# A change to a kernel

A Trainium2 kernel in raw Bass. Each change is traced through the code before it is run; then its result is given, and at the end why.

## The inputs

From the reference program:

~~~python
kernel_name = 'mk_sandwich_d1_jaxref_r8_802bb1'
~~~

The reference program's inputs, by name, type and shape:

~~~text
L0_attn_x: float32 [16, 512, 128]
L0_attn_in_proj_w: float32 [128, 512]
L0_attn_conv_w: float32 [256, 4]
L0_attn_conv_b: float32 [256]
L0_attn_x_proj_w: float32 [256, 40]
L0_attn_dt_proj_w: float32 [8, 256]
L0_attn_dt_proj_b: float32 [256]
L0_attn_A_log: float32 [256, 16]
L0_attn_D_param: float32 [256]
L0_attn_out_proj_w: float32 [256, 128]
L0_ffn_wqkv: float32 [2, 128, 1536]
L0_ffn_q_scale: float32 [2, 64]
L0_ffn_k_scale: float32 [2, 64]
L0_ffn_wo: float32 [2, 512, 128]
L0_ffn_ln_g: float32 [2, 128]
L0_ffn_ln_b: float32 [2, 128]
L0_ffn_w1: float32 [2, 128, 682]
L0_ffn_b1: float32 [2, 682]
L0_ffn_w2: float32 [2, 341, 128]
L0_ffn_b2: float32 [2, 128]
~~~

## The kernel

This version passes the check below. Parts that the changes do not touch are left out, as marked.

~~~python
from contextlib import ExitStack
import numpy as np
import concourse.bass as bass
from concourse import mybir
F32 = mybir.dt.float32
BF16 = mybir.dt.bfloat16
I32 = mybir.dt.int32
ALU = mybir.AluOpType
ACT = mybir.ActivationFunctionType
AX = mybir.AxisListType.X
B, T, D = 16, 512, 128
P = 128
# ... lines 13 to 18 stand in the diff
HID = 341
HCH = [(0, 128), (128, 128), (256, HID - 256)]
EPS = 1e-5
NEG = -1.0e30
# ... lines 23 to 42 stand in the diff
        self.sem, self.per, self.step = sem, per, step
    def __call__(self, b, i=0):
        return self.sem, (b * self.per + i + 1) * self.step
class Engine:
    def __init__(self, e):
        self.e, self.seen, self.table = e, {}, None
    def wait_ge(self, sem, value):
        if self.seen.get(sem.num, 0) < value:
            self.seen[sem.num] = value
            self.e.wait_ge(sem, value)
    def use_table(self, name):
        if self.table != name:
            self.table = name
            self.e.preload_act_table_set(name)
def weave(word, **streams):
    for part in word.split():
# ... lines 59 to 63 left out
def build(nc, a, out):
    with ExitStack() as ctx:
        def sb(name, shape, dt=F32):
            return ctx.enter_context(nc.sbuf_tensor(name, shape, dt))
        def sig(name, per, step=1):
            return Signal(ctx.enter_context(nc.semaphore(name)), per, step)
        mb = [ctx.enter_context(nc.psum_tensor(f"f_bank{n}", [P, T], F32)) for n in range(4)]
        lb = [ctx.enter_context(nc.psum_tensor(f"b_bank{n}", [P, T], F32)) for n in range(4)]
# ... lines 72 to 87 stand in the diff
        wo = sb("wo", [P, DEPTH, NC, D])
        ln_g = sb("ln_g", [P, DEPTH])
        ln_b = sb("ln_b", [P, DEPTH])
        w1 = sb("w1", [P, DEPTH, 2 * HID])
# ... lines 92 to 111 stand in the diff
            def __init__(self, n, banks, qr, kr, q_t, sq, m1, m2):
                self.banks = banks
                self.h_t = sb(f"h_t{n}", [P, T])
# ... lines 115 to 130 stand in the diff
                self.squared, self.summed = s("squared", 8), s("summed", 8)
                self.v_copied = s("v_copied", 4)
                self.rotated, self.added, self.last_added = s("rotated", 8), s("added", 7), s("last_added", 1)
                self.k_norm_step, self.q_norm_step = s("k_norm_step", 12), s("q_norm_step", 13)
                self.k_normed = s("k_normed", 4)
                self.qk_turned, self.qk_copied = s("qk_turned", 8), s("qk_copied", 8)
                self.v_shifted = [s("v_shifted_up", 1, 16), s("v_shifted_down", 1, 16)]
                self.scored, self.peaked, self.biased = s("scored", 8), s("peaked", 8), s("biased", 8)
                self.weighed, self.p_turned = s("weighed", 8), s("p_turned", 8)
                self.p_copied, self.p_copied_act = s("p_copied", 6), s("p_copied_act", 2)
                self.valued, self.inverted, self.o_done = s("valued", 8), s("inverted", 8), s("o_done", 8)
                self.o_turned, self.o_copied = s("o_turned", 4), s("o_copied", 4)
                self.wo_done, self.x_added = s("wo_done", 1), s("x_added", 1)
            def p_ready(self, b, hd):
                if hd % 4 == 3:
                    return self.p_copied_act(b, hd // 4)
                return self.p_copied(b, hd - hd // 4)
        class Norm:
            def __init__(self, n, per):
# ... lines 150 to 153 left out
                self.stats = sig(f"stats{n}", per)
                self.aggregated = sig(f"aggregated{n}", per)
# ... lines 156 to 163 stand in the diff
        nf, nb_, ne = Norm("_front", 2), Norm("_back", 3), Norm("_enter", 1)
        rot = big["kr1"][:, 0:2, :].rearrange("p c (a t d) -> p (c a) t d", a=2, t=NT)
        q_flat = big["q_t1"][:, :, :].rearrange("p c n -> p (c n)")
        n_pad = NCONV - 1 + T
# ... lines 168 to 184 stand in the diff
        e_turned, e_copied = sig("e_turned", 1), sig("e_copied", 1)
# ... lines 186 to 200 stand in the diff
        f_shifted, f_left, f_right = sig("f_shifted", 2), sig("f_left", 2), sig("f_right", 2)
        f_normed, f_turned, f_copied = sig("f_normed", 2), sig("f_turned", 2), sig("f_copied", 2)
# ... lines 203 to 205 left out
        w_loaded, tables_loaded = sig("w_loaded", 1, 16), sig("tables_loaded", 1, 16)
        a_exp, tables_made = sig("a_exp", 1), sig("tables_made", 1)
# ... lines 208 to 224 stand in the diff
            (w1[:, :, :], a["L0_ffn_w1"].rearrange("l p n -> p l n")),
# ... lines 226 to 230 left out
        for l in range(DEPTH):
            more_loads.append((wo[:, l, :, :], a["L0_ffn_wo"][l, :, :].rearrange("(c p) n -> p c n", p=P)))
            for c, (c0, n) in enumerate(HCH):
                more_loads.append((w2[0:n, l, c, :], a["L0_ffn_w2"][l, c0:c0 + n, :]))
# ... lines 235 to 247 stand in the diff
                op = e.bn_stats(w.stat[:, t, :], src(t))
            op.then_inc(w.stats.sem, 1)
        def dve_norm_scale(E, e, w, b, i):
# ... lines 251 to 255 left out
            e.tensor_scalar(w.ve[:, :], w.mv[:, :, 1], EPS, None, ALU.add).then_inc(w.eps_added.sem, 1)
# ... lines 257 to 264 left out
        def pe_turn(e, bank, src):
# ... lines 266 to 276 stand in the diff
            dve_norm_stats(e, ne, b, 0, lambda t: x_in[:, t, :])
# ... lines 278 to 280 left out
            if b > 1:
                E.wait_ge(*wb.x_added(b - 2))
# ... lines 283 to 286 left out
            for h in range(NH2):
                E.wait_ge(*tap_made(b, h))
                for k in range(NCONV - 1):
                    if k:
                        E.wait_ge(*conv_step(b, 3 * h + k - 1))
# ... lines 292 to 313 stand in the diff
                E.wait_ge(*dt_log(b, h))
                E.wait_ge(*dt_clipped(b, h))
                e.tensor_tensor(dt[:, h, :], dt[:, h, :], dt_abs[:, h, :], ALU.add).then_inc(dt_made.sem, 1)
# ... lines 317 to 325 stand in the diff
            yield
            E.wait_ge(*e_copied(b))
            for i, bank in enumerate((B1, B0, B1, B0)):
                if i > 1:
                    E.wait_ge(*tap_made(b, i - 2))
                e.matmul(bank[:, :], w_in[:, i * P:(i + 1) * P], xn_t, start=True,
                         stop=True).then_inc(in_projected.sem, 1)
# ... lines 333 to 349 stand in the diff
            yield
            for h, bank in enumerate((B1, B0)):
# ... lines 352 to 354 left out
                e.activation(cv[:, h, :], bank[:, :], ACT.Identity, bias=conv_b[:, h:h + 1],
# ... lines 356 to 363 stand in the diff
            for h in range(NH2):
                E.wait_ge(*conv_step(b, 3 * h + 2))
# ... lines 366 to 378 stand in the diff
                e.activation(dt_abs[:, h, :], bank[:, :], ACT.Abs, bias=dt_b[:, h:h + 1]).then_inc(dt_size.sem, 1)
                yield
            E.use_table(EXP_LN)
            for h in range(NH2):
                E.wait_ge(*dt_size(b, h))
                e.activation(dt_abs[:, h, :], dt_abs[:, h, :], ACT.Exp, scale=-1.0).then_inc(dt_exp.sem, 1)
            for h in range(NH2):
                E.wait_ge(*dt_exp(b, h))
# ... lines 387 to 484 stand in the diff
            yield
            dve_norm_scale(E, e, nf, b, 1)
# ... lines 487 to 489 left out
            dve_normalise(E, e, nf, b, 1, lambda t: x2_next[:, t, :],
                          lambda t: x1_next[:, t, :]).then_inc(x2_made.sem, 1)
# ... lines 492 to 512 stand in the diff
            E.wait_ge(*y_normed(b))
# ... lines 514 to 516 left out
            e.tensor_tensor(x1_next[:, :, :], m_ln[:, :, :], x_in[:, :, :], ALU.add).then_inc(x1_made.sem, 1)
# ... lines 518 to 523 left out
        RING = (1, 2, 3, 1, 2, 3, 1, 2)
        TURNED_IN = (0, 0, 0, 0, 1, 2, 0, 3)
        def pe_attention(E, e, b, w, l, x):
            L0, L1, L2, L3 = w.banks
            def project(t, part):
                if part == 2:
                    i, bank = (2, 5, 7, 9)[t], L0
# ... lines 531 to 534 left out
                else:
                    k = t if part else 4 + t
                    bank = w.banks[RING[k]]
                    if k > 2:
                        E.wait_ge(*w.rotated(b, k - 3))
# ... lines 540 to 546 stand in the diff
                elif t < 3:
# ... lines 548 to 554 left out
                elif n == 6:
# ... lines 556 to 562 stand in the diff
            E.wait_ge(*w.h_copied(b))
            if w is wb and b < B - 1:
                E.wait_ge(*du_made(b + 1, 1))
# ... lines 566 to 578 left out
            for i in range(HEADS + 2):
                if i < HEADS:
                    hd, bank = i, (L0, L1)[i % 2]
# ... lines 582 to 629 left out
        def act_attention(E, e, b, w, l):
            L0, L1, L2, L3 = w.banks
# ... lines 632 to 634 left out
            e.activation(w.h_t[DH:, 1:T], L0[DH:, 0:T - 1], ACT.Copy).then_inc(w.h_copied.sem, 1)
            yield
            if w is wb and b < B - 1:
                E.wait_ge(*du_made(b + 1, 1))
            def square(k):
# ... lines 640 to 642 left out
                e.activation(w.sq[:, k % 2, :], w.banks[RING[k]][:, :], ACT.Square).then_inc(w.squared.sem, 1)
            def value(t):
                E.wait_ge(*w.projected(b, (2, 5, 7, 9)[t]))
                e.activation(w.v[:, t, :, 0:DH], heads(L0[:, :]), ACT.Copy).then_inc(w.v_copied.sem, 1)
            def channel_major(n):
# ... lines 648 to 653 stand in the diff
                             (value, 2), (square, 5), (value, 3), (square, 6), (channel_major, 0), (channel_major, 1),
# ... lines 655 to 660 left out
            for i in range(HEADS + 1):
                if i < HEADS:
                    hd, bank = i, (L0, L1)[i % 2]
# ... lines 664 to 682 left out
        def dve_attention(E, e, b, w, l, x):
# ... lines 684 to 714 left out
            def rotate(t, part, norms=()):
                k = t if part else 4 + t
                bank = w.banks[RING[k]]
                E.wait_ge(*w.squared(b, k))
                e.tensor_reduce(w.ss[:, part, t, :], heads(w.sq[:, t % 2, :]), AX, ALU.add).then_inc(w.summed.sem, 1)
# ... lines 720 to 728 left out
                e.tensor_tensor(halves(w.m2[:, t % 2, :]), halves(bank[:, :])[:, :, ::-1, :], table[1],
                                ALU.mult).then_inc(w.rotated.sem, 1)
# ... lines 731 to 738 stand in the diff
            for t in range(NT):
                yield from rotate(t, 1)
# ... lines 741 to 747 left out
            for i in range(HEADS + 2):
                if i < HEADS:
                    hd, bank = i, (L0, L1)[i % 2]
# ... lines 751 to 760 left out
                if 0 <= hd < HEADS and hd % 4 != 3:
# ... lines 762 to 764 left out
                    e.tensor_copy(w.p_t[:, hd % 2, :], L2[:, :]).then_inc(w.p_copied.sem, 1)
                    yield
                if i > 1:
                    hd = i - 2
                    E.wait_ge(*w.valued(b, hd))
                    e.reciprocal(w.rd[:, hd, :], ot[:, :, DH]).then_inc(w.inverted.sem, 1)
                    yield
                    E.wait_ge(*w.inverted(b, hd))
                    e.tensor_tensor(w.o[:, :, hd * DH:(hd + 1) * DH], ot[:, :, 0:DH],
                                    w.rd[:, hd, :].unsqueeze(2).to_broadcast([P, NT, DH]),
                                    ALU.mult).then_inc(w.o_done.sem, 1)
                    yield
            E.wait_ge(*w.wo_done(b))
            e.tensor_tensor(x[:, :, :], x[:, :, :], tm(L3), ALU.add).then_inc(w.x_added.sem, 1)
            yield
        def pool_attention(E, e, b, w):
# ... lines 781 to 787 stand in the diff
                E.wait_ge(*w.added(b, t))
                e.tensor_tensor(heads(w.kr[:, t, :]), heads(w.kr[:, t, :]),
                                w.rn[:, 1, t, :].unsqueeze(2).to_broadcast([P, HEADS, DH]),
                                ALU.mult).then_inc(w.k_normed.sem, 1)
# ... lines 792 to 805 left out
        def sp_attention(E, e, b, w):
            E.wait_ge(*w.v_copied(b, 3))
            e.dma_start(w.vs[0:WIN, 1:NT, :, :], w.v[WIN:, 0:NT - 1, :, :]).then_inc(w.v_shifted[0].sem, 16)
            yield
            e.dma_start(w.vs[WIN:, :, :, :], w.v[0:WIN, :, :, :]).then_inc(w.v_shifted[1].sem, 16)
            yield
        def pe_feed_forward(E, e, b, l):
# ... lines 813 to 816 left out
            e.matmul(sh[:, 1:, :], shift[:, 1, :], xa[:, 0:NT - 1, DH:], start=False, stop=True,
                     skip_group_check=True).then_inc(f_shifted.sem, 1)
            yield
            E.wait_ge(*f_normed(b, l))
            pe_turn(e, L1, lambda n: h2[:, n, :]).then_inc(f_turned.sem, 1)
            yield
            E.wait_ge(*f_copied(b, l))
            for c, (c0, n) in enumerate(HCH):
# ... lines 825 to 833 left out
                e.matmul(L0[0:n, :], w1[:, l, c0:c0 + n], h2_t, start=True, stop=True).then_inc(a_projected.sem, 1)
                yield
# ... lines 836 to 844 stand in the diff
            L0, L1 = lb[0], lb[1]
            sh = L0[:, 0:NT * DH].rearrange("p (t d) -> p t d", t=NT)
# ... lines 847 to 849 left out
            e.activation(h2[:, :, DH:], sh, ACT.Copy).then_inc(f_right.sem, 1)
            yield
            E.wait_ge(*f_turned(b, l))
            e.activation(h2_t, L1[:, :], ACT.Identity, bias=ln_b[:, l:l + 1],
                         scale=ln_g[:, l:l + 1]).then_inc(f_copied.sem, 1)
# ... lines 855 to 863 left out
        def dve_feed_forward(E, e, b, l):
            L0, L1 = lb[0], lb[1]
# ... lines 866 to 939 left out
        def sp_first(E, e):
            for dst, src in first_loads:
                e.dma_start(dst, src, allow_slow_non_contiguous=True).then_inc(w_loaded.sem, 16)
        def sp_tables(E, e):
            for dst, src in more_loads:
                e.dma_start(dst, src, allow_slow_non_contiguous=True).then_inc(tables_loaded.sem, 16)
        def dve_first(E, e):
            e.memset(half[:, :], -0.5)
            for w in (wf, wb):
                e.memset(w.h_t[DH:, 0:1], 0.0)
# ... lines 950 to 973 stand in the diff
            def body(e):
                E = Engine(e)
                for k in range(-2, B):
# ... lines 977 to 979 left out
                    weave(ORDER[name],
                          B=(back if k >= 0 else none)(E, e, k),
# ... lines 982 to 984 left out
        with nc.Block() as block:
            block.sync(lambda e: sp_first(Engine(e), e))
# ... lines 987 to 1000 stand in the diff
        with nc.Block() as block:
# ... lines 1002 to 1010 left out
def constants():
    f = np.float32
    c = {"c_ident": np.eye(P, dtype=f)}
    sh = np.zeros((2, P, P), f)
# ... lines 1015 to 1021 stand in the diff
    m = np.zeros((P, NT, P), bool)
# ... lines 1023 to 1029 left out
    base = (hi + f(0.4 * DH)) / f(1.4 * DH)
# ... lines 1031 to 1049 left out
~~~

## The check

Each version is built for the chip and then run in the instruction-level simulator with its race detector on. The run must end, and the outputs must be finite and agree with the reference within bounds. A version can fail by a data race, a semaphore race, a deadlock, NaN or inf, wrong values, a read of memory that it has not written, or a refusal by the build. The simulator fills memory that was never written with NaN and refuses most reads of bytes that still belong to an earlier tile.

## Change 1, to the kernel above

~~~diff
--- before.py
+++ after.py
@@ -13,6 +13,7 @@
 NT = T // P
 DI, NH2 = 256, 2
 NS, NCONV, RANK = 16, 4, 8
+NG, NSCAN, SLOTS = DI // 16, 32, 3
 DEPTH, HEADS, DH, WIN = 2, 8, 64, 64
 INNER = HEADS * DH
 NC = INNER // P
@@ -23,20 +24,11 @@
 MAGIC = 0x5F3759DF
 EXP_LN, GELU, SILU = "natural_log_exp_and_others", "gelu_and_others", "silu_and_others"
 ORDER = {
-    "pe": (
-        "F3 B1 F9 B1 F1 B1 F3 B1 F1 B1 F8 B2 F1 B1 F5 B1 F6 B1 F2 B1 F1 B1 F9 B1 F2 B1 F2 B1 F3 B1 F5 B2 F1 B1 F1 "
-        "B1 F1 B1 F1 B4 F1 B1 F1 B1 F1 B1 F1 B1 F2 B1 F2 B1 F2 B1 F2 B4 F1 B4 F2 B6 F1 B5 F3 B2 F2 B1 F1 B2 F1 B2 "
-        "F2 B1 F3 B1 E1 F2 E2 F4 B1 E1 F1 B1 F1 E1 F4 E1 B1 F4 E2 F1 B4 F2 B1 F3"),
-    "act": (
-        "F7 B2 F6 B2 F7 B1 F1 B1 F9 B1 F2 B1 F1 B1 F8 B1 F3 B3 F4 B10 F2 B1 F2 B2 F2 B1 F1 B1 F4 B1 F1 B2 F2 B3 "
-        "F2 B2 F1 B1 F2 B1 F3 B1 F1 B3 F2 E1 B1 F1 E4 F2 B1 F1 E1 F2 E1 F1 B1 E2 B1 E1 B1 E1 F4"),
-    "dve": (
-        "B2 F7 B1 F2 B1 F2 B1 F14 B1 F2 B1 F4 B1 F4 B1 F10 B1 F2 B1 F2 B1 F2 B1 F2 B1 F2 B1 F2 B1 F2 B1 F2 B1 F3 "
-        "B1 F1 B2 F1 B11 F2 B4 F1 B4 F2 B2 F1 E1 B7 F1 B1 F2 B1 F1 B1 F1 B1 F1 B1 F2 B1 F1 B1 F1 B1 F2 B1 F1 B2 "
-        "F1 B1 F3 B1 F3 B1 F3 B2 F1 B1 F2 B1 F2 B2 F2 B7 F2 E1 B5 F1 B7 F1 B2 F2 B3 F2 B1 F1 B1 F5 B1 F2 B1 F11 "
-        "B1 E1 F2 B1 F3 B1 F2 B1 F3 B1 F1 E1 F3 E4 F2 E1 F11 E2 F2 E1 B1 E1 F1 B1 F1 B1 E1 B5 F1"),
-    "pool": "F3 B1 F20 B1 F6 B1 F1 B1 F4 B2 F2 B2 F1 B4 F11 E1 B1 E1 B1 E3",
-    "sp": "E1 B1 F2 B2",
+    "pe": "B1 F1 E1",
+    "act": "B1 F1 E1",
+    "dve": "B1 F1 E1",
+    "pool": "B1 F1 E1",
+    "sp": "B1 F1 E1",
 }
 class Signal:
     def __init__(self, sem, per, step=1):
@@ -72,16 +64,17 @@
         ident = sb("ident", [P, P])
         identb = sb("identb", [P, P], BF16)
         shift = sb("shift", [P, 2, P])
-        selb = sb("selb", [96, 2 * NS], BF16)
+        sel = sb("sel", [P, 2, 32])
         maskb = sb("maskb", [P, NT * P], BF16)
         half = sb("half", [P, NT])
         w_in = sb("w_in", [P, 2 * DI])
         conv_w = sb("conv_w", [P, NH2, NCONV])
         conv_b = sb("conv_b", [P, NH2])
-        w_x = sb("w_x", [P, NH2, RANK + 2 * NS])
-        w_dt = sb("w_dt", [2 * NS + RANK, DI])
+        w_x = sb("w_x", [P, NH2, RANK])
+        w_spread = sb("w_spread", [P, 4, NH2, P])
+        w_dt = sb("w_dt", [P, DI])
         dt_b = sb("dt_b", [P, NH2])
-        a_neg = sb("a_neg", [P, NH2, NS])
+        a_neg = sb("a_neg", [P, NSCAN])
         d_par = sb("d_par", [P, NH2])
         w_out = sb("w_out", [P, NH2, D])
         wqkv = sb("wqkv", [P, DEPTH, 3 * INNER])
@@ -92,20 +85,16 @@
         b1 = sb("b1", [P, DEPTH, 6])
         w2 = sb("w2", [P, DEPTH, 3, D])
         tab = sb("tab", [P, DEPTH, 4, NT, DH])
-        scl = sb("scl", [P, DEPTH, 4, DH])
         x_in = sb("x_in", [P, NT, D])
-        u = sb("u", [P, NH2, T])
-        zs = sb("zs", [P, NH2, T])
-        bc3 = sb("bc3", [96, T], BF16)
-        dt = sb("dt", [P, NH2, T])
-        du = sb("du", [P, NH2, T])
-        da = sb("da", [P, 2, NH2, T])
-        dbu = sb("dbu", [P, NH2, T])
-        hs = sb("hs", [P, 2, NH2, T])
-        cs = sb("cs", [P, 2, T])
-        gy = sb("gy", [P, 2, NH2, T])
-        m_ln = gy[:, 0, 0, :].rearrange("p (t d) -> p t d", t=NT)
-        yg = hs[:, 0, :, :]
+        u_both = sb("u", [P, 2, NH2, T])
+        zs_both = sb("zs", [P, 2, NH2, T])
+        spread = sb("spread", [P, SLOTS, 2, T])
+        scl = spread[:, 0, 0, :].rearrange("p (l q d) -> p l q d", l=DEPTH, q=4)
+        c_all = sb("c_all", [P, 2, T])
+        da = sb("da", [P, 4, T])
+        hs = sb("hs", [P, 4, T])
+        gy = sb("gy", [P, 8, T])
+        m_ln = gy[:, 0, :].rearrange("p (t d) -> p t d", t=NT)
         x1_next = sb("x1_next", [P, NT, D])
         x2_next = sb("x2_next", [P, NT, D])
         class Attention:
@@ -115,16 +104,16 @@
                 self.sq, self.m1, self.m2, self.qr, self.kr, self.q_t = sq, m1, m2, qr, kr, q_t
                 self.ss = sb(f"ss{n}", [P, 2, NT, HEADS])
                 self.rn = sb(f"rn{n}", [P, 2, NT, HEADS])
-                self.rn_t = sb(f"rn_t{n}", [P, 2, NT, HEADS])
                 self.rq8 = sb(f"rq8{n}", [P, NT, HEADS])
                 self.v = sb(f"v{n}", [P, NT, HEADS, DH + 1])
                 self.vs = sb(f"vs{n}", [P, NT, HEADS, DH + 1])
                 self.k_t = sb(f"k_t{n}", [P, NC, WIN + T])
-                self.mx = sb(f"mx{n}", [P, HEADS, NT])
-                self.nb = sb(f"nb{n}", [P, HEADS, NT])
+                peaks = sb(f"peaks{n}", [P, 2, HEADS, NT])
+                self.mx, self.nb = peaks[:, 0, :, :], peaks[:, 1, :, :]
+                self.rn_t = peaks[:, :, :, :].rearrange("p a h t -> p a (h t)").rearrange("p a (t h) -> p a t h", t=NT)
                 self.rd = sb(f"rd{n}", [P, HEADS, NT])
                 self.pr = m1[:, :, :].rearrange("p b (t k) -> p b t k", t=NT)
-                self.p_t, self.o, self.o_t = m2, qr, q_t
+                self.p_t, self.o, self.o_t = m2, kr, q_t
                 s = lambda name, per, step=1: sig(f"{name}{n}", per, step)
                 self.x_turned, self.h_copied = s("x_turned", 1), s("h_copied", 1)
                 self.projected = s("projected", 12)
@@ -156,8 +145,8 @@
                 self.eps_added = sig(f"eps_added{n}", per)
                 self.scaled = sig(f"scaled{n}", per)
         flat2 = lambda x: x[:, :, :, :].rearrange("p a b n -> p (a b) n")
-        wf = Attention(0, mb, qr=flat2(da), kr=flat2(hs), q_t=flat2(gy), sq=dbu, m1=cs, m2=sb("m20", [P, 2, T]))
-        big = {n: sb(n, [P, NC, T]) for n in ("qr1", "kr1", "q_t1")}
+        wf = Attention(0, mb, qr=da, kr=hs, q_t=gy[:, 0:4, :], sq=gy[:, 4:6, :], m1=gy[:, 6:8, :], m2=c_all)
+        big = {n: sb(n, [P, c, T]) for n, c in (("qr1", 2), ("kr1", NC), ("q_t1", NC))}
         mid = {n: sb(n, [P, 2, T]) for n in ("sq1", "m11", "m21")}
         wb = Attention(1, lb, qr=big["qr1"], kr=big["kr1"], q_t=big["q_t1"], sq=mid["sq1"], m1=mid["m11"],
                        m2=mid["m21"])
@@ -168,17 +157,18 @@
         x_pad = q_flat[:, 0:NH2 * n_pad].rearrange("p (h n) -> p h n", h=NH2)
         e_xn = q_flat[:, NH2 * n_pad:NH2 * n_pad + T].rearrange("p (t d) -> p t d", t=NT)
         xn_t = big["qr1"][:, 1, :]
-        bc_r1 = big["qr1"][0:32, 2, :]
-        dt_r = big["qr1"][0:2 * NS + RANK, 3, :]
-        bc_mid = mid["sq1"][0:32, 0, 0:T // 2].bitcast(BF16)
+        dt_r = q_flat[0:RANK, NH2 * n_pad:NH2 * n_pad + T]
         cv, dt_abs = mid["m11"], mid["m21"]
-        a_log = big["kr1"][:, 2:4, 0:NS]
+        dt, du = wb.k_t[:, 0:2, WIN:], wb.k_t[:, 2:4, WIN:]
+        mask_f = big["kr1"][:, 3, :]
+        w_bc = big["kr1"][:, 2, NSCAN:NSCAN + NH2 * 2 * NS].rearrange("p (h n) -> p h n", h=NH2)
+        a_log = big["kr1"][:, 2, 0:NSCAN]
         x_cur = sb("x_cur", [P, NT, D])
         xa = sb("xa", [P, NT, D])
         h2 = sb("h2", [P, NT, D])
         h2_t = big["qr1"][:, 0, :]
         ge = big["kr1"][:, 0:2, :]
-        ff = sb("ff", [P, 3, T])
+        ff = wb.vs[:, 1:, :, :].rearrange("p t h d -> p (t h d)")[:, 0:3 * T].rearrange("p (c n) -> p c n", c=3)
         o_buf = h2
         x_loaded = sig("x_loaded", 1, 16)
         pad_zeroed, e_normed = sig("pad_zeroed", 1), sig("e_normed", 1)
@@ -186,15 +176,20 @@
         in_projected = sig("in_projected", 4)
         tap_made, conv_step = sig("tap_made", 2), sig("conv_step", 6)
         z_made, u_made = sig("z_made", 2), sig("u_made", 2)
-        x_projected, bc_high, dt_taken = sig("x_projected", 1), sig("bc_high", 1), sig("dt_taken", 1)
-        bc_rest, bc_middle, bc_low, bc_mid_copied = (sig("bc_rest", 1), sig("bc_middle", 1), sig("bc_low", 1),
-                                                     sig("bc_mid_copied", 1))
+        x_projected, dt_taken = sig("x_projected", 1), sig("dt_taken", 1)
         dt_projected, dt_size, dt_clipped = sig("dt_projected", 2), sig("dt_size", 2), sig("dt_clipped", 2)
         dt_exp, dt_log = sig("dt_exp", 2), sig("dt_log", 2)
         dt_made, du_made = sig("dt_made", 2), sig("du_made", 2)
-        b_spread, c_spread, c_copied = sig("b_spread", NS), sig("c_spread", NS), sig("c_copied", NS)
-        decayed, fed, scanned = sig("decayed", 2 * NS), sig("fed", 2 * NS), sig("scanned", 2 * NS)
-        read_out, summed_up = sig("read_out", 2 * NS), sig("summed_up", 2 * NS)
+        dt_stored, du_stored = sig("dt_stored", 1, 16), sig("du_stored", 1, 16)
+        slot_loaded = [sig(f"slot_loaded{n}", 1, 16) for n in range(SLOTS)]
+        b_spread, c_spread, c_copied = sig("b_spread", 2), sig("c_spread", 2), sig("c_copied", 2)
+        decayed, fed, scanned = sig("decayed", NSCAN), sig("fed", NSCAN), sig("scanned", NSCAN)
+        read_out, summed_up = sig("read_out", NSCAN), sig("summed_up", NSCAN // 4)
+        def loaded(b, g):
+            n = b * NG + g
+            return slot_loaded[n % SLOTS](n // SLOTS)
+        def slot(b, g):
+            return (b * NG + g) % SLOTS
         skipped, gated, out_projected = sig("skipped", 2), sig("gated", 2), sig("out_projected", 1)
         y_normed, x1_made, x2_made = sig("y_normed", 1), sig("x1_made", 1), sig("x2_made", 1)
         x2_copied, x1_copied = sig("x2_copied", 1), sig("x1_copied", 1)
@@ -208,17 +203,19 @@
         first_loads = [
             (ident[:, :], a["c_ident"]),
             (w_in[:, :], a["L0_attn_in_proj_w"]),
-            (w_x[:, :, 0:2 * NS], a["L0_attn_x_proj_w"][:, RANK:].rearrange("(h p) n -> p h n", p=P)),
-            (w_x[:, :, 2 * NS:], a["L0_attn_x_proj_w"][:, 0:RANK].rearrange("(h p) n -> p h n", p=P)),
-            (w_dt[2 * NS:, :], a["L0_attn_dt_proj_w"]),
+            (w_x[:, :, :], a["L0_attn_x_proj_w"][:, 0:RANK].rearrange("(h p) n -> p h n", p=P)),
+            (w_dt[0:RANK, :], a["L0_attn_dt_proj_w"]),
             (conv_w[:, :, :], a["L0_attn_conv_w"].rearrange("(h p) k -> p h k", p=P)),
             (conv_b[:, :], a["L0_attn_conv_b"].rearrange("(h p) -> p h", p=P)),
             (dt_b[:, :], a["L0_attn_dt_proj_b"].rearrange("(h p) -> p h", p=P)),
         ]
         more_loads = [
-            (cs[:, 0, :], a["c_mask"]),
-            (cs[0:96, 1, 0:2 * NS], a["c_sel"]),
-            (a_log[:, :, :], a["L0_attn_A_log"].rearrange("(h p) k -> p h k", p=P)),
+            (mask_f, a["c_mask"]),
+            (w_bc, a["L0_attn_x_proj_w"][:, RANK:].rearrange("(h p) n -> p h n", p=P)),
+            (sel[:, :, :], a["c_sel"]),
+            *((a_log[n * 16:(n + 1) * 16, k::2][:, 8 * h + 4 * w:8 * h + 4 * w + 4],
+               a["L0_attn_A_log"][:, 8 * k + n:8 * k + n + 1].rearrange("(h j w e) n -> h w e (j n)", h=2, j=4, w=2)[h, w, :, :])
+              for n in range(8) for k in range(2) for h in range(NH2) for w in range(2)),
             (d_par[:, :], a["L0_attn_D_param"].rearrange("(h p) -> p h", p=P)),
             (w_out[:, :, :], a["L0_attn_out_proj_w"].rearrange("(h p) n -> p h n", p=P)),
             (wqkv[:, :, :], a["L0_ffn_wqkv"].rearrange("l p n -> p l n")),
@@ -235,13 +232,15 @@
                 for g in range(2):
                     src = a["L0_ffn_b1"][l:l + 1, g * HID + c0:g * HID + c0 + n]
                     more_loads.append((b1[0:n, l, 3 * g + c:3 * g + c + 1], src.rearrange("a p -> p a")))
-            more_loads.append((w2[n:n + 1, l, 2, :], a["L0_ffn_b2"][l:l + 1, :]))
+            more_loads.append((w2[96:97, l, 2, :], a["L0_ffn_b2"][l:l + 1, :]))
             for q, name in ((0, "L0_ffn_q_scale"), (2, "L0_ffn_k_scale")):
                 src = a[name][l:l + 1, :]
                 hd = DH // 2
                 for dst, piece in ((scl[:, l, q, :], src), (scl[:, l, q + 1, 0:hd], src[:, hd:DH]),
                                    (scl[:, l, q + 1, hd:DH], src[:, 0:hd])):
                     more_loads.append((dst, piece.to_broadcast([P, piece.shape[1]])))
+        steps = nc.dram_tensor("steps", (2, DI, 2, T), F32, kind="Internal").ap()
+        b_all, dbu, y_sum, b_out = mb[0:2], mb[2], mb[3], mb[0]
         tm = lambda bank: bank[:, :].rearrange("p (t d) -> p t d", t=NT)
         def dve_norm_stats(e, w, b, i, src):
             for t in range(NT):
@@ -266,11 +265,23 @@
             for n in range(4):
                 op = e.transpose(bank[:, n * P:(n + 1) * P], src(n), ident[:, :])
             return op
+        def group_rows(b, g):
+            h, w, j = g // 8, g // 4 % 2, g % 4
+            c0 = h * P + j * 32 + w * 16
+            return steps[b % 2, c0:c0 + 16, :, :].rearrange("e k t -> e (k t)").unsqueeze(0).to_broadcast([8, 16, 2 * T])
         def sp_enter(E, e, b):
             if b > 0:
                 E.wait_ge(*x1_made(b - 1))
             e.dma_start(x_in[:, :, :], a["L0_attn_x"][b:b + 1, :, :].rearrange(
                 "b (t p) d -> p (b t) d", p=P)).then_inc(x_loaded.sem, 16)
+            yield
+        def sp_spill(E, e, b):
+            for h in range(NH2):
+                E.wait_ge(*dt_made(b, h))
+            e.dma_start(steps[b % 2, :, 0, :].rearrange("(h p) t -> p h t", p=P), dt[:, :, :]).then_inc(dt_stored.sem, 16)
+            yield
+            E.wait_ge(*du_made(b, 1))
+            e.dma_start(steps[b % 2, :, 1, :].rearrange("(h p) t -> p h t", p=P), du[:, :, :]).then_inc(du_stored.sem, 16)
             yield
         def dve_enter(E, e, b):
             E.wait_ge(*x_loaded(b))
@@ -292,22 +303,15 @@
                     e.scalar_tensor_tensor(cv[:, h, :], x_pad[:, h, k:k + T], conv_w[:, h, k:k + 1], cv[:, h, :],
                                            ALU.mult, ALU.add).then_inc(conv_step.sem, 1)
                     yield
-            E.wait_ge(*bc_high(b))
-            E.wait_ge(*dt_taken(b))
-            e.tensor_tensor(bc_r1, lb[3][0:32, :], bc3[0:32, :], ALU.subtract).then_inc(bc_rest.sem, 1)
-            yield
-            E.wait_ge(*bc_rest(b))
-            e.tensor_copy(bc_mid, bc_r1).then_inc(bc_middle.sem, 1)
-            yield
-            E.wait_ge(*bc_middle(b))
-            e.tensor_tensor(bc3[64:96, :], bc_r1, bc_mid, ALU.subtract).then_inc(bc_low.sem, 1)
-            yield
             for h in range(NH2):
                 E.wait_ge(*dt_size(b, h))
+                if b > 0:
+                    E.wait_ge(*dt_stored(b - 1))
                 e.tensor_scalar(dt[:, h, :], lb[2 + h][:, :], dt_b[:, h:h + 1], 0.0, ALU.add,
                                 ALU.max).then_inc(dt_clipped.sem, 1)
                 yield
         def pool_enter(E, e, b):
+            u, zs = u_both[:, b % 2, :, :], zs_both[:, b % 2, :, :]
             pool_norm(E, e, ne, b, 0)
             yield
             for h in range(NH2):
@@ -317,9 +321,12 @@
                 yield
                 E.wait_ge(*dt_made(b, h))
                 E.wait_ge(*u_made(b, h))
+                if b > 0:
+                    E.wait_ge(*du_stored(b - 1))
                 e.tensor_tensor(du[:, h, :], dt[:, h, :], u[:, h, :], ALU.mult).then_inc(du_made.sem, 1)
                 yield
         def pe_enter(E, e, b):
+            u, zs = u_both[:, b % 2, :, :], zs_both[:, b % 2, :, :]
             B0, B1 = lb[2], lb[3]
             E.wait_ge(*e_normed(b))
             pe_turn(e, B0, lambda n: e_xn[:, n, :]).then_inc(e_turned.sem, 1)
@@ -333,17 +340,16 @@
                 yield
             E.wait_ge(*u_made(b, 1))
             for h in range(NH2):
-                op = e.matmul(B1[0:2 * NS + RANK, :], w_x[:, h, :], u[:, h, :], start=h == 0, stop=h == 1)
+                op = e.matmul(B1[0:RANK, :], w_x[:, h, :], u[:, h, :], start=h == 0, stop=h == 1)
             op.then_inc(x_projected.sem, 1)
             yield
             E.wait_ge(*dt_taken(b))
             for h, bank in enumerate((B0, B1)):
-                if h:
-                    E.wait_ge(*bc_rest(b))
-                e.matmul(bank[:, :], w_dt[32:40, h * P:(h + 1) * P], dt_r[32:40, :], start=True,
+                e.matmul(bank[:, :], w_dt[0:RANK, h * P:(h + 1) * P], dt_r, start=True,
                          stop=True).then_inc(dt_projected.sem, 1)
                 yield
         def act_enter(E, e, b):
+            u, zs = u_both[:, b % 2, :, :], zs_both[:, b % 2, :, :]
             B0, B1 = lb[2], lb[3]
             E.wait_ge(*e_turned(b))
             e.activation(xn_t, B0[:, :], ACT.Copy).then_inc(e_copied.sem, 1)
@@ -356,8 +362,8 @@
                              scale=conv_w[:, h, NCONV - 1:NCONV]).then_inc(tap_made.sem, 1)
                 yield
             E.use_table(SILU)
-            if b > 0:
-                E.wait_ge(*x1_made(b - 1))
+            if b > 1:
+                E.wait_ge(*x1_made(b - 2))
             for h, bank in enumerate((B1, B0)):
                 E.wait_ge(*in_projected(b, 2 + h))
                 e.activation(zs[:, h, :], bank[:, :], ACT.Silu).then_inc(z_made.sem, 1)
@@ -366,13 +372,7 @@
                 e.activation(u[:, h, :], cv[:, h, :], ACT.Silu).then_inc(u_made.sem, 1)
             yield
             E.wait_ge(*x_projected(b))
-            if b > 0:
-                E.wait_ge(*summed_up(b - 1, 2 * NS - 1))
-            e.activation(bc3[0:32, :], B1[0:32, :], ACT.Copy).then_inc(bc_high.sem, 1)
-            e.activation(dt_r[32:40, :], B1[32:40, :], ACT.Copy).then_inc(dt_taken.sem, 1)
-            yield
-            E.wait_ge(*bc_rest(b))
-            e.activation(bc3[32:64, :], bc_r1, ACT.Copy).then_inc(bc_mid_copied.sem, 1)
+            e.activation(dt_r, B1[0:RANK, :], ACT.Copy).then_inc(dt_taken.sem, 1)
             yield
             for h, bank in enumerate((B0, B1)):
                 E.wait_ge(*dt_projected(b, h))
@@ -387,98 +387,98 @@
                 e.activation(dt_abs[:, h, :], dt_abs[:, h, :], ACT.Ln, bias=1.0).then_inc(dt_log.sem, 1)
             yield
         def pe_front(E, e, b):
-            B0, B1, B2, B3 = mb
-            acc = (B0, B1)
-            E.wait_ge(*du_made(b, 1))
-            E.wait_ge(*bc_low(b))
-            E.wait_ge(*bc_mid_copied(b))
+            u, zs = u_both[:, b % 2, :, :], zs_both[:, b % 2, :, :]
+            E.wait_ge(*u_made(b, 1))
             if b > 0:
                 E.wait_ge(*wf.x_added(b - 1))
             else:
                 E.wait_ge(*tables_made(0))
-            def add_states(n):
+            for k, (bank, done) in enumerate(zip(mb, (b_spread, b_spread, c_spread, c_spread))):
                 for h in range(NH2):
-                    E.wait_ge(*read_out(b, 2 * n + h))
-                    e.matmul(acc[h][:, :], ident[:, :], gy[:, n % 2, h, :], start=n == 0,
-                             stop=n == NS - 1).then_inc(summed_up.sem, 1)
-                    yield
-            for n in range(NS):
-                if n:
-                    E.wait_ge(*fed(b, 2 * n - 1))
-                e.matmul(B2[:, :], selb[:, n:n + 1].to_broadcast([96, P]), bc3[:, :], start=True,
-                         stop=True).then_inc(b_spread.sem, 1)
-                yield
-                if n:
-                    E.wait_ge(*c_copied(b, n - 1))
-                e.matmul(B3[:, :], selb[:, NS + n:NS + n + 1].to_broadcast([96, P]), bc3[:, :], start=True,
-                         stop=True).then_inc(c_spread.sem, 1)
-                yield
-                if n:
-                    yield from add_states(n - 1)
-            yield from add_states(NS - 1)
+                    op = e.matmul(bank[:, :], w_spread[:, k, h, :], u[:, h, :], start=h == 0, stop=h == 1)
+                op.then_inc(done.sem, 1)
+                yield
+            for m in range(NSCAN // 4):
+                h, w, j0 = m // 4, m // 2 % 2, 2 * (m % 2)
+                if m == 0:
+                    E.wait_ge(*c_copied(b, 1))
+                elif m == 4:
+                    E.wait_ge(*skipped(b, 0))
+                E.wait_ge(*read_out(b, 4 * m + 3))
+                for k in range(2):
+                    for j in range(2):
+                        op = e.matmul(y_sum[32 * (j0 + j):32 * (j0 + j) + 32, :], sel[:, w, :],
+                                      gy[:, (4 * m + 2 * j + k) % 8, :], start=w == 0 and k == 0, stop=w == 1 and k == 1,
+                                      skip_group_check=True)
+                op.then_inc(summed_up.sem, 1)
+                yield
             E.wait_ge(*gated(b, 1))
             for t in range(NT):
                 for h in range(NH2):
-                    op = e.matmul(B2[:, t * P:(t + 1) * P], yg[:, h, t * P:(t + 1) * P], w_out[:, h, :], start=h == 0,
-                                  stop=h == 1)
+                    op = e.matmul(b_out[:, t * P:(t + 1) * P], u[:, h, t * P:(t + 1) * P], w_out[:, h, :],
+                                  start=h == 0, stop=h == 1)
             op.then_inc(out_projected.sem, 1)
             yield
             E.wait_ge(*x2_made(b))
             yield from pe_attention(E, e, b, wf, 0, x2_next)
         def act_front(E, e, b):
-            E.wait_ge(*du_made(b, 1))
             if b > 0:
                 E.wait_ge(*wf.x_added(b - 1))
             else:
                 E.wait_ge(*tables_made(0))
-            for n in range(NS):
-                j = n % 2
-                for h in range(NH2):
-                    if n > 1:
-                        E.wait_ge(*scanned(b, 2 * n - 4 + h))
-                    E.use_table(EXP_LN)
-                    e.activation(da[:, j, h, :], dt[:, h, :], ACT.Exp,
-                                 scale=a_neg[:, h, n:n + 1]).then_inc(decayed.sem, 1)
-                    yield
-                E.wait_ge(*c_spread(b, n))
-                if n > 1:
-                    E.wait_ge(*read_out(b, 2 * n - 3))
-                e.activation(cs[:, j, :], mb[3][:, :], ACT.Copy).then_inc(c_copied.sem, 1)
+            def decay(s):
+                E.wait_ge(*loaded(b, s // 2))
+                if s > 3:
+                    E.wait_ge(*scanned(b, s - 4))
+                E.use_table(EXP_LN)
+                e.activation(da[:, s % 4, :], spread[:, slot(b, s // 2), 0, :], ACT.Exp,
+                             scale=a_neg[:, s:s + 1]).then_inc(decayed.sem, 1)
+            decay(0)
+            yield
+            for k, bank in enumerate((dbu, y_sum)):
+                E.wait_ge(*c_spread(b, k))
+                e.activation(c_all[:, k, :], bank[:, :], ACT.Copy).then_inc(c_copied.sem, 1)
+                yield
+            for s in range(1, NSCAN):
+                decay(s)
                 yield
             yield from act_attention(E, e, b, wf, 0)
         def dve_front(E, e, b):
-            B0, B1, B2, B3 = mb
-            acc = (B0, B1)
-            E.wait_ge(*du_made(b, 1))
+            u, zs = u_both[:, b % 2, :, :], zs_both[:, b % 2, :, :]
             if b > 0:
                 E.wait_ge(*wf.x_added(b - 1))
-            for n in range(NS):
-                j = n % 2
-                for h in range(NH2):
-                    E.wait_ge(*b_spread(b, n))
-                    if n:
-                        E.wait_ge(*scanned(b, 2 * n - 2 + h))
-                    e.tensor_tensor(dbu[:, h, :], du[:, h, :], B2[:, :], ALU.mult).then_inc(fed.sem, 1)
-                    yield
-                    E.wait_ge(*fed(b, 2 * n + h))
-                    E.wait_ge(*decayed(b, 2 * n + h))
-                    if n > 1:
-                        E.wait_ge(*read_out(b, 2 * n - 4 + h))
-                    e.tensor_tensor_scan(hs[:, j, h, :], da[:, j, h, :], dbu[:, h, :], 0.0, ALU.mult,
-                                         ALU.add).then_inc(scanned.sem, 1)
-                    yield
-            for h in range(NH2):
-                E.wait_ge(*summed_up(b, 2 * NS - 2 + h))
-                e.scalar_tensor_tensor(yg[:, h, :], u[:, h, :], d_par[:, h:h + 1], acc[h][:, :], ALU.mult,
+            def skip(h):
+                E.wait_ge(*summed_up(b, 4 * h + 3))
+                e.scalar_tensor_tensor(u[:, h, :], u[:, h, :], d_par[:, h:h + 1], y_sum[:, :], ALU.mult,
                                        ALU.add).then_inc(skipped.sem, 1)
-                yield
+            E.wait_ge(*c_copied(b, 0))
+            for s in range(NSCAN):
+                E.wait_ge(*b_spread(b, s % 2))
+                E.wait_ge(*loaded(b, s // 2))
+                if s:
+                    E.wait_ge(*scanned(b, s - 1))
+                e.tensor_tensor(dbu[:, :], spread[:, slot(b, s // 2), 1, :], b_all[s % 2][:, :],
+                                ALU.mult).then_inc(fed.sem, 1)
+                yield
+                E.wait_ge(*fed(b, s))
+                E.wait_ge(*decayed(b, s))
+                if s > 3:
+                    E.wait_ge(*read_out(b, s - 4))
+                e.tensor_tensor_scan(hs[:, s % 4, :], da[:, s % 4, :], dbu[:, :], 0.0, ALU.mult,
+                                     ALU.add).then_inc(scanned.sem, 1)
+                yield
+                if s == 20:
+                    skip(0)
+                    yield
+            skip(1)
+            yield
             E.wait_ge(*out_projected(b))
-            dve_norm_stats(e, nf, b, 0, lambda t: B2[:, t * P:(t + 1) * P])
+            dve_norm_stats(e, nf, b, 0, lambda t: b_out[:, t * P:(t + 1) * P])
             yield
             dve_norm_scale(E, e, nf, b, 0)
             yield
             dve_normalise(E, e, nf, b, 0, lambda t: m_ln[:, t, :],
-                          lambda t: B2[:, t * P:(t + 1) * P]).then_inc(y_normed.sem, 1)
+                          lambda t: b_out[:, t * P:(t + 1) * P]).then_inc(y_normed.sem, 1)
             yield
             E.wait_ge(*x1_made(b))
             dve_norm_stats(e, nf, b, 1, lambda t: x1_next[:, t, :])
@@ -492,21 +492,20 @@
             yield
             yield from dve_attention(E, e, b, wf, 0, x2_next)
         def pool_front(E, e, b):
-            for n in range(NS):
-                j = n % 2
-                for h in range(NH2):
-                    E.wait_ge(*scanned(b, 2 * n + h))
-                    E.wait_ge(*c_copied(b, n))
-                    if n > 1:
-                        E.wait_ge(*summed_up(b, 2 * n - 4 + h))
-                    elif b > 0:
-                        E.wait_ge(*wf.x_added(b - 1))
-                    e.tensor_tensor(gy[:, j, h, :], hs[:, j, h, :], cs[:, j, :], ALU.mult).then_inc(read_out.sem, 1)
-                    yield
+            u, zs = u_both[:, b % 2, :, :], zs_both[:, b % 2, :, :]
+            for s in range(NSCAN):
+                E.wait_ge(*c_copied(b, s % 2))
+                E.wait_ge(*scanned(b, s))
+                if s > 7:
+                    E.wait_ge(*summed_up(b, s // 4 - 2))
+                elif b > 0:
+                    E.wait_ge(*wf.x_added(b - 1))
+                e.tensor_tensor(gy[:, s % 8, :], hs[:, s % 4, :], c_all[:, s % 2, :], ALU.mult).then_inc(read_out.sem, 1)
+                yield
             for h in range(NH2):
                 E.wait_ge(*skipped(b, h))
                 E.wait_ge(*z_made(b, h))
-                e.tensor_tensor(yg[:, h, :], yg[:, h, :], zs[:, h, :], ALU.mult).then_inc(gated.sem, 1)
+                e.tensor_tensor(u[:, h, :], u[:, h, :], zs[:, h, :], ALU.mult).then_inc(gated.sem, 1)
                 yield
             pool_norm(E, e, nf, b, 0)
             yield
@@ -540,7 +539,6 @@
                 e.matmul(bank[:, :], w.h_t[:, t * P:(t + 1) * P], wqkv[:, l, part * INNER:(part + 1) * INNER],
                          start=True, stop=True).then_inc(w.projected.sem, 1)
             def turn(t, part):
-                src = w.kr if part else w.qr
                 n = 2 * t + part
                 if part:
                     E.wait_ge(*w.k_normed(b, t))
@@ -556,7 +554,7 @@
                     E.wait_ge(*w.qk_copied(b, 3))
                 else:
                     E.wait_ge(*w.rotated(b, (0, 0, 0, 0, 6, 7, 0, 5)[n]))
-                pe_turn(e, w.banks[TURNED_IN[n]], lambda c: src[:, t, c * P:(c + 1) * P]).then_inc(
+                pe_turn(e, w.banks[TURNED_IN[n]], lambda c: (w.kr[:, t, c * P:(c + 1) * P] if part else w.qr[:, t % 2, c * P:(c + 1) * P])).then_inc(
                     w.qk_turned.sem, 1)
             pe_turn(e, L0, lambda n: x[:, n, :]).then_inc(w.x_turned.sem, 1)
             yield
@@ -648,6 +646,9 @@
                 t, part = n // 2, n % 2
                 dst, off = (w.k_t, WIN) if part else (w.q_t, 0)
                 E.wait_ge(*w.qk_turned(b, n))
+                if n == 1 and w is wb and b < B - 1:
+                    E.wait_ge(*dt_stored(b + 1))
+                    E.wait_ge(*du_stored(b + 1))
                 e.activation(dst[:, :, off + t * P:off + (t + 1) * P], w.banks[TURNED_IN[n]][:, :].rearrange(
                     "p (c n) -> p c n", c=NC), ACT.Copy).then_inc(w.qk_copied.sem, 1)
             for piece, n in ((square, 0), (square, 1), (value, 0), (square, 2), (square, 3), (value, 1), (square, 4),
@@ -731,8 +732,9 @@
                 yield
                 yield from some(norms, 2)
                 if k == 7:
+                    E.wait_ge(*w.qk_turned(b, 2))
                     E.wait_ge(*w.rotated(b, 7))
-                    e.tensor_tensor(w.qr[:, t, :], w.m1[:, t % 2, :], w.m2[:, t % 2, :],
+                    e.tensor_tensor(w.qr[:, t % 2, :], w.m1[:, t % 2, :], w.m2[:, t % 2, :],
                                     ALU.add).then_inc(w.last_added.sem, 1)
                     yield
             k_norms, q_norms = inverse_norms(1, w.k_norm_step), inverse_norms(0, w.q_norm_step)
@@ -781,7 +783,9 @@
             def add(t, part):
                 k = t if part else 4 + t
                 E.wait_ge(*w.rotated(b, k))
-                e.tensor_tensor((w.qr, w.kr)[part][:, t, :], w.m1[:, t % 2, :], w.m2[:, t % 2, :],
+                if part == 0 and t > 1:
+                    E.wait_ge(*w.qk_turned(b, 2 * t - 4))
+                e.tensor_tensor(w.kr[:, t, :] if part else w.qr[:, t % 2, :], w.m1[:, t % 2, :], w.m2[:, t % 2, :],
                                 ALU.add).then_inc(w.added.sem, 1)
             def normalise_key(t):
                 E.wait_ge(*w.k_norm_step(b, 11))
@@ -836,9 +840,9 @@
             E.wait_ge(*f_gated(b, 3 * l + 2))
             for t in range(NT):
                 for c, (c0, n) in enumerate(HCH):
-                    k = n + (c == 2)
-                    op = e.matmul(L0[:, t * P:(t + 1) * P], ff[0:k, c, t * P:(t + 1) * P], w2[0:k, l, c, :],
-                                  start=c == 0, stop=c == 2)
+                    e.matmul(L0[:, t * P:(t + 1) * P], ff[0:n, c, t * P:(t + 1) * P], w2[0:n, l, c, :], start=c == 0,
+                             stop=False)
+                op = e.matmul(L0[:, t * P:(t + 1) * P], w_dt[96:97, 0:P], w2[96:97, l, 2, :], start=False, stop=True)
             op.then_inc(f_out.sem, 1)
             yield
         def act_feed_forward(E, e, b, l):
@@ -950,24 +954,26 @@
                 e.memset(w.k_t[:, :, 0:WIN], 0.0)
                 e.memset(w.v[:, :, :, :], 1.0)
                 e.memset(w.vs[0:WIN, 0, :, :], 0.0)
-            E.wait_ge(*w_loaded(len(first_loads) - 1))
-            e.memset(ff[:, 2, :], 1.0)
+            e.memset(w_dt[96:, :], 1.0)
         def dve_tables(E, e):
             E.wait_ge(*tables_loaded(len(more_loads) - 1))
             e.tensor_copy(identb[:, :], ident[:, :])
-            e.tensor_copy(maskb[:, :], cs[:, 0, :])
-            e.tensor_copy(selb[:, :], cs[0:96, 1, 0:2 * NS])
+            e.tensor_copy(maskb[:, :], mask_f)
+            for k in range(4):
+                for h in range(NH2):
+                    e.tensor_copy(w_spread[:, k, h, :].rearrange("p (n e) -> p n e", e=16),
+                                  w_bc[:, h, 8 * k:8 * k + 8].unsqueeze(2).to_broadcast([P, 8, 16]))
             for l in range(DEPTH):
                 for q in range(4):
                     e.tensor_tensor(tab[:, l, q, :, :], rot[:, q, :, :],
                                     scl[:, l, q:q + 1, :].to_broadcast([P, NT, DH]), ALU.mult)
             E.wait_ge(*a_exp(0))
-            e.tensor_scalar(a_neg[:, :, :], a_neg[:, :, :], -1.0, None, ALU.mult).then_inc(tables_made.sem, 1)
+            e.tensor_scalar(a_neg[:, :], a_neg[:, :], -1.0, None, ALU.mult).then_inc(tables_made.sem, 1)
             yield
         def act_tables(E, e):
             E.wait_ge(*tables_loaded(len(more_loads) - 1))
             E.use_table(EXP_LN)
-            e.activation(a_neg[:, :, :], a_log[:, :, :], ACT.Exp).then_inc(a_exp.sem, 1)
+            e.activation(a_neg[:, :], a_log, ACT.Exp).then_inc(a_exp.sem, 1)
             yield
         def program(name, enter, front, back, tables=None):
             none = lambda *_: iter(())
@@ -987,14 +993,25 @@
             block.vector(lambda e: dve_first(Engine(e), e))
         nc.all_engine_barrier()
         def sp_front(E, e, b):
-            return sp_attention(E, e, b, wf)
+            if b == 0:
+                E.wait_ge(*tables_made(0))
+            E.wait_ge(*dt_stored(b))
+            E.wait_ge(*du_stored(b))
+            for g in range(NG):
+                n = b * NG + g - SLOTS
+                if n >= 0:
+                    E.wait_ge(*scanned(n // NG, 2 * (n % NG) + 1))
+                e.dma_start(spread[:, slot(b, g), :, :], group_rows(b, g)).then_inc(loaded(b, g)[0], 16)
+                yield
+            yield from sp_attention(E, e, b, wf)
         def sp_all(e):
             E = Engine(e)
             for k in range(-2, B):
                 weave(ORDER["sp"],
                       B=sp_back(E, e, k) if k >= 0 else iter(()),
                       F=sp_front(E, e, k + 1) if 0 <= k + 1 < B else iter(()),
-                      E=sp_enter(E, e, k + 2) if k + 2 < B else iter(()))
+                      E=sp_enter(E, e, k + 2) if k + 2 < B else iter(()),
+                      S=sp_spill(E, e, k + 2) if k + 2 < B else iter(()))
                 if k == -2:
                     sp_tables(E, e)
             E.wait_ge(*stored(B - 1))
@@ -1015,7 +1032,11 @@
     sh[0, np.arange(P - 1), np.arange(1, P)] = 1
     sh[1, P - 1, 0] = 1
     c["c_shift"] = sh
-    c["c_sel"] = np.tile(np.eye(2 * NS, dtype=f), (3, 1))
+    sel = np.zeros((8, 16, 2, 2, 16), f)
+    for w in range(2):
+        for r in range(16):
+            sel[:, r, w, w, r] = 1
+    c["c_sel"] = sel.reshape(P, 2, 32)
     q, k = np.arange(P)[:, None], np.arange(P)[None, :]
     i = q % WIN
     bad = (i + WIN < k) | (i + WIN > k + WIN)
~~~

### Trace

1. The hunks in order.
   - Constants NG=16, NSCAN=32 and SLOTS=3 are added.
   - All five `ORDER` words become `"B1 F1 E1"`.
   - Buffers: `sel`, `w_spread`, `spread`, `c_all`, doubled `u`/`zs`, and new aliases for `dt`, `du`, `ff`, `scl`, `rn_t`, `mask_f`, `a_log`, `w_bc`.
   - Semaphores: `dt_stored`, `du_stored`, `slot_loaded[3]`; scan counts resized.
   - Loads: `a_log` in 16x4 pieces, `w_bc`, and the `b2` row on partition 96.
   - DRAM tensor `steps`; new `group_rows` and `sp_spill`.
   - Enter streams: the three-piece bf16 split goes; `dt`, `du` and `zs` waits change.
   - Front streams: 32 packed scans, with `dbu`=mb[2], `y_sum`=mb[3], `b_all`=mb[0:2].
   - Attention: `qr` has two slots, with new `qk_turned` and stored waits.
   - Feed forward: the bias becomes a K=1 matmul.
   - Tables, `sp_front`, stream `S` and `c_sel` change.

2. Packing of the scans. Step s has g=s//2 and k=s%2. `group_rows` takes c0=h*128+j*32+w*16 with g=8h+4w+j. The `a_log` source splits channels as `(h j w e)`, and its target column is 2*(8h+4w+j)+k. For s=20: g=10, h=1, w=0, j=2, c0=192, and column 20 receives state 8k+n of those channels. Partition n*16+e matches `w_spread`'s `(n e)`. The numbering agrees.

3. Do the spread slots get overwritten early? n=b*16+g, and `loaded` gives slot n%3 at (n//3+1)*16. Group 3 waits for `scanned(0, 1)` before writing slot 0. That scan follows `fed` and `decayed` of step 1, the last readers of group 0. Only one load per slot is in flight, and the Trainium skill's DMA page advises one semaphore per in-flight slot. For b=0, `tables_made` covers the `scl` bytes in slot 0. This closes.

4. Does the scan ring lock? Pool at s=8 waits `summed_up(b, 0)`, which needs `read_out(b, 3)`. At s=24 it waits `summed_up(b, 4)`; PE at m=4 first needs `skipped(b, 0)`. DVE issues that skip after s=20, when `summed_up(b, 3)` needs only `read_out(b, 15)`. Pool reaches 15 without it. No cycle is inside the front by itself.

5. PSUM use. PE writes four banks from `w_spread`; ACT copies mb[2] and mb[3]. DVE waits `c_copied(b, 0)` before writing `dbu`; PE waits `c_copied(b, 1)` before summing into `y_sum`. The 32-row outputs start at 0, 32, 64 and 96, positions the skill's tensor page gives as legal, and the two column groups j0 use different quadrants, so their `start` flags clear separate zero regions. `b_out` reuses mb[0] after `gated(b, 1)`, which follows the last `fed`.

6. `steps` parity. Front(b) reads `steps[b % 2]` after both stored signals. Spill(b+2) needs `dt_made(b+2)`, whose DVE work is placed after front(b) has consumed every group. No overwrite appears.

7. Space. Additions are about 36 KiB per partition: u 4, zs 4, spread 12, c_all 4, gy 8, w_spread 4. Removals are about 33 KiB: dt, du, dbu, cs, m20 and half of qr1 at 4 each, ff 6, scl 2, bc3 1. The growth is small and the full total cannot be formed.

8. The order words. The old PE word has no `E` until about 60 parts have passed: `... F2 B1 F3 B1 E1 F2 E2 ...`. The new word is `"B1 F1 E1"`. `for part in word.split():` walks it, with the remaining pieces and the absent `S` left to lines not printed. On PE at k=0 the queue therefore holds piece 1 of back(0), piece 1 of front(1) and piece 1 of enter(2), before any second piece of back(0).

9. What does that enter piece wait for? `pe_enter` begins with `E.wait_ge(*e_normed(b))`, followed by `pe_turn(e, B0, ...)` and its `yield`. With b=2 the wait is for `e_normed` at 3. The writer of `e_xn` is the enter normalisation; its exact lines are among those left out of `dve_enter`. The printed part shows statistics, three omitted lines, then `if b > 1: E.wait_ge(*wb.x_added(b - 2))`, four omitted lines, and the tap loop. `e_xn` lies in `q_flat`, the storage of `wb.q_t` and `wb.o_t`, so the normalised write belongs behind that `x_added` wait.

10. Can `wb.x_added(0)` come first? It is DVE's last step of back attention: `E.wait_ge(*w.wo_done(b))`, then the add. `wo_done` comes from PE's back attention. `pe_attention` yields right after `x_turned`, so its end cannot lie in piece 1 of back(0). PE must pass its enter wait to reach it. The circle is PE at `e_normed(2)` → DVE at `wb.x_added(0)` → PE's later `wo_done(0)`.

11. Does some draining rule for the leftovers break the circle? If leftovers drain stream by stream, trouble comes a trip earlier: at k=-1 PE sits at `e_normed(1)` after one piece of front(0). DVE then drains front(0) and needs `summed_up(0, 3)` from PE's unreached front pieces, before it normalises for enter(1). If leftovers alternate, PE's first enter piece at k=0 is unchanged. DVE's own queue would also carry its `wb.x_added(0)` wait in an early round ahead of its back pieces that produce that increment. Both readings stop.

12. ACT has the same form: its first enter piece waits `e_turned(b)`, so it stands behind the same PE transpose while back(0)'s activations queue after it. SP at k=-2 issues spill(0) before `sp_tables`; enter(0) uses only weights from `first_loads`, so that place alone does not stop.

13. Other places, briefly. `k_t` storage of `dt`/`du` is guarded before the n=1 key copy by both stored waits. `qr` slot reuse waits `qk_turned(b, 0)` and `(b, 2)`. The bias row uses partition 96 for both operands, with `w_dt[96:, :]` set to 1.0 apart from the eight loaded rows.

14. Weighing. The packed indices, slots and banks hold together. The new issue order puts an enter wait ahead of the work that releases it, on every schedule, since each queue is in order. The forecast is a hang in an early trip of the pipeline; the main doubt is the unseen body of `weave` and the omitted `dve_enter` lines.

Verdict before the run: it deadlocks (chance of passing: 7 in 100).

### Result

The version was refused by the build.

~~~text
AssertionError: ran out of SBUF while allocating tensor h2 (dt.float32[128, 4, 128]); need 2048B, have 992B (base=228352, top=229344)
  line 1068, in kernel: build(nc, aps, out)
  line 168, in build: h2 = sb("h2", [P, NT, D])
  line 59, in sb: return ctx.enter_context(nc.sbuf_tensor(name, shape, dt))
~~~

## Trying a fix

The message's allocator line puts `h2` at base 228352 under top 229344: 992 bytes remain, 2048 are needed, 1056 are missing. Change 1 adds `spread` (12288), `w_spread`, doubled `u`/`zs` and larger scan buffers, exceeding its savings. A repair must remove at least 1056 bytes per partition. `big["kr1"][:, 3, :]` is idle during feed forward, and slots 0 and 1 already serve as `ge` there. Reuse rests on the likely ordering of omitted reads and writes. The printed order words hold a second stop: DVE enter(1) waits `x_loaded(1)`, SP first waits `x1_made(0)`, and that follows DVE's unfinished front(0). Steps 8 and 9 name the placement. Each word must finish B, then F, then E; SP also needs S.

~~~diff
--- before.py
+++ after.py
@@ -25,9 +25,9 @@
 EXP_LN, GELU, SILU = "natural_log_exp_and_others", "gelu_and_others", "silu_and_others"
 ORDER = {
-    "pe": "B1 F1 E1",
-    "act": "B1 F1 E1",
-    "dve": "B1 F1 E1",
-    "pool": "B1 F1 E1",
-    "sp": "B1 F1 E1",
+    "pe": "B999 F999 E999",
+    "act": "B999 F999 E999",
+    "dve": "B999 F999 E999",
+    "pool": "B999 F999 E999",
+    "sp": "B999 F999 E999 S999",
 }
 class Signal:
@@ -166,5 +166,5 @@
         x_cur = sb("x_cur", [P, NT, D])
         xa = sb("xa", [P, NT, D])
-        h2 = sb("h2", [P, NT, D])
+        h2 = big["kr1"][:, 3, :].rearrange("p (t d) -> p t d", t=NT)
         h2_t = big["qr1"][:, 0, :]
         ge = big["kr1"][:, 0:2, :]
~~~

The alias removes the whole 2048-byte request and leaves 992 bytes for any later small tensor. Finishing B, F and E in turn places every printed producer before its later consumer. The 999 counts rely on the unseen `weave` accepting exhausted streams, which the old words likely already required at k=-2. The chief risks are an omitted wait around `h2` or `o_buf`, and a race or build fault in the new scan that the space failure hid. Chance of passing: 57 in 100.

The patched version failed with a semaphore race.

~~~text
SemaphoreRace: The program ends on core 0 but no engine of the core is ordered after these semaphore increments. Wait for each on core 0 before the program ends (a plain Pool drain also waits for Pool's own DMAs):
  semaphore $227 w_loaded: SP (I-55) (incremented it to 64), SP (I-56) (incremented it to 80), SP (I-57) (incremented it to 96), SP (I-58) (incremented it to 112)
~~~

### A second try, on top of the first

The `h2` allocation fault is gone, and this run reported no deadlock. Another fault that the build refusal hid now shows. `first_loads` has seven DMAs: `ident`, `w_in`, `w_x`, `w_dt`, `conv_w`, `conv_b` and `dt_b`. Each adds 16 to `w_loaded`, so the last reaches 112. The message names SP I-55 to I-58, at 64, 80, 96 and 112: the last four loads. Change 1 deleted `E.wait_ge(*w_loaded(len(first_loads) - 1))` from `dve_first`; no printed wait on that semaphore remains. A repair can wait for all 112 before the barrier, since every engine uses these weights afterwards. The old place, before the final memset, supplies this through DVE and `nc.all_engine_barrier()`. Other new DMA semaphores, `dt_stored`, `du_stored` and `slot_loaded`, have printed waits.

~~~diff
--- before.py
+++ after.py
@@ -955,4 +955,5 @@
                 e.memset(w.v[:, :, :, :], 1.0)
                 e.memset(w.vs[0:WIN, 0, :, :], 0.0)
+            E.wait_ge(*w_loaded(len(first_loads) - 1))
             e.memset(w_dt[96:, :], 1.0)
         def dve_tables(E, e):
~~~

`w_loaded(6)` asks for 112, exactly the sum of seven loads, so the wait can end and covers every increment named. The barrier then orders all engines after the weights. No space or count changes, and SP's seven loads wait for nothing. A remaining risk is a data race or wrong value that this report hid, mainly in the aliases of `kr1` and the packed scan; the complete-looking semaphore list weighs in favour. Chance of passing: 74 in 100.

The patched version passed the check.

The last run confirms that the `h2` alias fits and that all reported increments are awaited; the patched version was not run on a chip. The restored wait cures its fault. The 999 counts give up interleaving, and no run tested them alone. "Each word must finish B, then F, then E" is false: the old PE word began "F3 B1 F9 B1". "every engine uses these weights" is too wide: no printed SP or Pool piece does. The `kr1` reuse and `weave` handling were guesses at left-out lines.

## Why change 1 failed

The deciding rule for space is the allocator's limit. It agrees, to within 32 B at the top, with the Trainium skill's SBUF page: 224 KiB less 16 KiB of DMA scratch. By the printed shapes the change adds 37056 B and frees 34560 B, net +2496 B; without that growth the kernel fitted.

The second rule is the check's own: some engine has to be ordered after every DMA's semaphore increment before the program ends. Before the change, the DVE wait in `dve_first`, followed by the barrier, supplied that. The same pair also put the first loads ahead of the engines that read them.

The trace in hindsight. Step 7 went wrong. It reckoned roughly 36 KiB added and 33 KiB freed, then closed with "The growth is small and the full total cannot be formed." It assumed that about 3 KiB of growth had room.

The printed shapes do give a deciding lower bound. Together with `h2` they come to 213144 B, above the about 212,800 B that is usable (the skill's page gives about 208 KiB), by about 300 B before any `Norm` tensor or padding. The same sum less 2496 B, about 210648 B, fits, which is why the kernel before the change could be built.

Steps 8 to 12 predicted a hang under `"B1 F1 E1"`. No run tested those words: the build refused the failing version, and both tries already carried other `ORDER` words. The prediction leans on the unprinted rest of `weave` and `dve_enter`. If `weave` takes one piece per part, steps 9 to 11 also miss an earlier stop, which the first try names: at k=-1 DVE meets `x_loaded(1)` in its first enter piece. SP holds that load behind `x1_made(0)`, which needs the rest of DVE's front(0). Step 11 instead lets DVE drain front(0) in that trip. Step 8 also miscounts: 74 parts, not about 60, stand before the first `E` of the old PE word.

The list in step 1 leaves out that the change removes the `w_loaded` wait from `dve_first`, and no later step asks who waits for the first loads. The first try's run showed that fault, and the patched version has the wait again.

Step 13 is loose: the memset and the load write only rows 96 and up and rows 0 to 7 of `w_dt`; no printed line writes the rows between.

To carry over. When a change enlarges or doubles several SBUF buffers and aliases others away, add every printed per-partition size in bytes against 224 KiB less the 16 KiB scratch. A partial sum that already exceeds the limit decides the case even with some allocations unseen. When a change deletes a wait, look for another wait that still covers the same increments.
